# A change to a kernel

A Trainium2 kernel in raw Bass. Each change is traced through the code before it is run; then its result is given, and at the end why.

## The inputs

From the reference program:

~~~python
kernel_name = 'mk_adaln_attn_ffn_d1_seqx_r4_e64c4a'
~~~

The reference program's inputs, by name, type and shape:

~~~text
x: float32 [4, 512, 512]
fside_BxSxS_0: float32 [4, 512, 512]
cond_512: float32 [4, 128]
L0_cond_w: float32 [512]
L0_cond_u: float32 [512]
L0_attn_W_in: float32 [512, 512]
L0_attn_b_in: float32 [512]
L0_attn_W_decay: float32 [512, 512]
L0_attn_b_decay: float32 [512]
L0_attn_W_gate: float32 [512, 512]
L0_attn_b_gate: float32 [512]
L0_attn_W_out: float32 [512, 512]
L0_attn_b_out: float32 [512]
L0_attn_decay_bias: float32 [512]
L0_cond2_w: float32 [512]
L0_cond2_u: float32 [512]
L0_ffn_Wg: float32 [512, 8]
L0_ffn_w1: float32 [8, 512, 2048]
L0_ffn_w2: float32 [8, 2048, 512]
~~~

## The kernel

This version passes the check below.

~~~python
from contextlib import ExitStack
import math
import concourse.bass as bass
from concourse import mybir
F32 = mybir.dt.float32
F32R = mybir.dt.float32r
BF16 = mybir.dt.bfloat16
I32 = mybir.dt.int32
U32 = mybir.dt.uint32
ALU = mybir.AluOpType
ACT = mybir.ActivationFunctionType
AX = mybir.AxisListType
P = 128
B, T, C = 4, 512, 512
CT = C // P
TT = T // P
NE, DFF, TOPK = 8, 2048, 2
CAP = math.ceil(1.25 * B * T * TOPK / NE)
ST = CAP // P
ROW = C + NE + 1
NO_TOKEN = 1 << 20
CAPV, DEN_MIN = 30.0, 1e-8
FT = DFF // P
FC = 4
NC = FT // FC
PIECES = 2 * FC
W1C, W2C, U1C, U2C, BIN, BGATE, BOUT, BDEC, DBIAS = range(9)
GATE_TILES = [(0, e) for e in range(CT)] + [(m, e) for e in range(CT) for m in (1, 2)]
IN_PSUM = 2
Z_COPIES = len(GATE_TILES) - IN_PSUM
def first_batch(b):
    return isinstance(b, int) and b == 0
def at_least(b, n):
    return not isinstance(b, int) or b >= n
class Steps:
    def __init__(self, eng, sem, base):
        self.eng, self.sem, self.base, self.n = eng, sem, base, 0
    def mark(self, ins):
        ins.then_inc(self.sem, 1)
        self.n += 1
    def wait(self):
        self.eng.wait_ge(self.sem, self.base + self.n)
    def do(self, ins):
        self.mark(ins)
        self.wait()
def build_program(nc, x, fside, cond, w1c, u1c, W_in, b_in, W_decay, b_decay, W_gate, b_gate,
                  W_out, b_out, decay_bias, w2c, u2c, Wg, w1, w2, out):
    slots = nc.dram_tensor("slots", ((NE + 1) * CAP, ROW), F32, kind="Internal").ap()
    out_rows = out.rearrange("b t c -> (b t) c")
    with ExitStack() as ctx:
        def sb(name, shape, dt=F32):
            return ctx.enter_context(nc.sbuf_tensor(name, shape, dt))
        ident = sb("ident", [P, P])
        counts = sb("counts", [P, NE], I32)
        rows = sb("rows", [P, ST, ROW])
        with ExitStack() as conditionings:
            cond_buffers = [conditionings.enter_context(nc.sbuf_tensor(name, [P, 4, T], F32))
                            for name in ("scaled", "k_and_exp_k", "euk", "eukv", "sums_even", "sums_odd")]
        place0 = [sb(name, [P, FC, C], F32 if name[0] == "r" else F32R)
                  for name in ("raw1_0", "raw2_0", "w1h_0", "w1l_0", "w2h_0", "w2l_0")]
        load_sems = [ctx.enter_context(nc.semaphore(name)) for name in (
            "weights_in_even", "weights_in_odd", "rows_in", "weights_high", "weights_low")]
        with ExitStack() as phase:
            conditioning_and_routing(nc, phase, ident, counts, rows, cond_buffers, place0, load_sems, slots, out_rows, x, fside, cond, w1c, u1c,
                                     W_in, b_in, W_decay, b_decay, W_gate, b_gate, W_out, b_out,
                                     decay_bias, w2c, u2c, Wg, w1, w2)
        with ExitStack() as phase:
            experts(nc, phase, ident, counts, rows, place0, load_sems, slots, out_rows, w1, w2)
def load_chunk(sp, sems, raw1, raw2, w1, w2, e, c):
    sp.dma_start(raw1, w1[bass.ds(e, 1), :, c * FC * P:(c + 1) * FC * P].rearrange("o (t p) f -> p (o t) f", p=P)).then_inc(sems[c % 2], 16)
    sp.dma_start(raw2, w2[bass.ds(e, 1), c * FC * P:(c + 1) * FC * P, :].rearrange("o (t p) n -> p (o t) n", p=P)).then_inc(sems[c % 2], 16)
def load_slot_rows(sp, sem, rows, slots, e):
    sp.dma_start(rows[:], slots[bass.ds(e * CAP, CAP)].rearrange("(i p) c -> p i c", p=P)).then_inc(sem, 16)
def pieces(place):
    raw1, raw2, w1h, w1l, w2h, w2l = place
    return ([(raw1[:, n], w1h[:, n], w1l[:, n]) for n in range(CT)] +
            [(raw2[:, n], w2h[:, n], w2l[:, n]) for n in range(FC)])
def weight_high(nc, piece, s_wh):
    raw, high, _ = piece
    nc.scalar.activation(high, raw, ACT.Copy).then_inc(s_wh, 1)
def weight_low(nc, piece, s_wl):
    raw, high, low = piece
    nc.vector.tensor_tensor(low, raw, high.bitcast(F32), ALU.subtract).then_inc(s_wl, 1)
def conditioning_and_routing(nc, ctx, ident, counts, rows, cond_buffers, place0, load_sems, slots, out_rows, x, fside, cond, w1c, u1c,
                             W_in, b_in, W_decay, b_decay, W_gate, b_gate, W_out, b_out,
                             decay_bias, w2c, u2c, Wg, w1, w2):
    def sb(name, shape, dt=F32):
        return ctx.enter_context(nc.sbuf_tensor(name, shape, dt))
    def ps(name, shape, dt=F32):
        return ctx.enter_context(nc.psum_tensor(name, shape, dt))
    def sem(name):
        return ctx.enter_context(nc.semaphore(name))
    lower = sb("lower", [P, P], BF16)
    ones = sb("ones", [P, P], BF16)
    expert_no = sb("expert_no", [P, TT, NE])
    slot_base = sb("slot_base", [P, TT, NE])
    token_no = sb("token_no", [P, B * TT], U32)
    vec = sb("vec", [P, 9, CT])
    wm = sb("wm", [P, 4, CT, C])
    wg = sb("wg", [P, CT, NE])
    tf = sb("tf", [P, B])
    half_tf = sb("half_tf", [P, B])
    neg_scale = sb("neg_scale", [P, B])
    ew = sb("ew", [P, 2, CT])
    decay = sb("decay", [P, B * 2 * CT])
    one_m = sb("one_m", [P, B * 2 * CT])
    one_md2 = sb("one_md2", [P, B * 2 * CT])
    bdec = sb("bdec", [P, CT])
    x_rows = rows[:, 0:TT, 0:C]
    f_rows = sb("f_rows", [P, TT, C])
    xT = sb("xT", [P, 2, CT, T])
    kT = cond_buffers[1][:, 0:2]
    ek = cond_buffers[1][:, 2:4]
    ekv = sb("ekv", [P, 2, T])
    euk, eukv = (cond_buffers[n][:].rearrange("p (r c) t -> p r c t", r=2) for n in (2, 3))
    sums = [cond_buffers[n][:].rearrange("p (c n) t -> p c n t", c=2) for n in (4, 5)]
    scaled = cond_buffers[0][:].rearrange("p (c n) t -> p c n t", c=2)
    recip0 = sb("recip0", [P, 2, T])
    r1T = sb("r1T", [P, 2, CT, T])
    ratio2 = sb("ratio2", [P, 2, CT, T])
    sig = sb("sig", [P, CT, T])
    z_in = sb("z_in", [P, CT, T])
    z_dec = sb("z_dec", [P, CT, T])
    z_gate = sb("z_gate", [P, CT, T])
    x2_rows = sb("x2_rows", [P, TT, C])
    r2_rows = sb("r2_rows", [P, TT, ROW])
    logit = sb("logit", [P, TT, NE])
    top = sb("top", [P, TT, NE])
    top_i = sb("top_i", [P, TT, NE], U32)
    top_f = sb("top_f", [P, TT, NE])
    oh = sb("oh", [P, 2, TT, NE])
    sel = sb("sel", [P, TT, NE], BF16)
    carry = sb("carry", [P, NE], BF16)
    sel_sum = sb("sel_sum", [P, NE])
    pe_ = sb("prob", [P, TT, NE])
    psum_ = sb("prob_sum", [P, TT])
    slot_f = sb("slot_f", [P, TT, NE])
    slot_t = sb("slot_t", [P, TT, NE])
    dest_f = sb("dest_f", [P, 2, TT])
    dest = sb("dest", [P, 2, TT], U32)
    ps_f = ps("ps_f", [P, T])
    ps_x = ps("ps_x", [P, T])
    ps_mm = ps("ps_mm", [P, 3, T])
    bank = lambda e: ps_x[:] if e == 1 else ps_mm[:, (0, None, 1, 2)[e], :]
    ps_to = ps("ps_to", [P, C])
    ps_small = ps("ps_small", [P, 512])
    ps_logit = ps_small[:, 0:32].rearrange("p (i e) -> p i e", i=TT)
    ps_pos = ps_small[:, 32:64].rearrange("p (i e) -> p i e", i=TT)
    ps_count = ps_small[:, 64:72]
    ps_decay = ps("ps_decay", [P, 512])[:, 0:B * 2 * CT]
    s_vec, s_w, s_f_in, s_x_in = sem("vec_in"), sem("w_in"), sem("f_in"), sem("x_in")
    s_init, s_x2_out, s_x2_free, s_disp = sem("slots_init"), sem("x2_out"), sem("x2_rows_free"), sem("dispatched")
    s_pool_setup, s_template, s_consts = sem("pool_setup"), sem("template"), sem("consts_ready")
    s_setup_v, s_setup_a = sem("setup_dve"), sem("setup_act")
    s_f_tp, s_x_tp, s_k, s_xT = sem("f_transposed"), sem("x_transposed"), sem("k_ready"), sem("xT_ready")
    s_caps, s_ek, s_euk, s_ekv, s_eukv = sem("caps_ready"), sem("ek_ready"), sem("euk_ready"), sem("ekv_ready"), sem("eukv_ready")
    s_bwd, s_scaled, s_den, s_ln, s_rec, s_newton, s_ratio = (
        sem("bwd_done"), sem("scaled_ready"), sem("den_ready"), sem("ln_ready"), sem("recip_ready"),
        sem("newton_ready"), sem("ratio_ready"))
    s_fold, s_vt = sem("fold_steps"), sem("vectors_transposed")
    s_sig1, s_r1, s_mm, s_z, s_gates = sem("sig1_ready"), sem("r1_ready"), sem("mm_done"), sem("z_ready"), sem("gates_ready")
    s_rec_steps, s_y, s_wo, s_x2, s_sig2, s_r2 = (
        sem("recurrence_steps"), sem("y_ready"), sem("wout_done"), sem("x2_ready"), sem("sig2_ready"), sem("r2_ready"))
    s_to, s_ev_x2, s_ev_r2, s_logit = sem("rows_transposed"), sem("x2_rows_ready"), sem("r2_rows_ready"), sem("logits_done")
    s_route, s_shift, s_pexp, s_sel, s_pos, s_dest, s_count = (
        sem("route_steps"), sem("shift_ready"), sem("prob_exp"), sem("sel_ready"), sem("pos_done"), sem("dest_ready"), sem("count_done"))
    N_V = 9
    N_VEC = N_V + 1
    ROUTE_STEPS = 17 + 2 * TT
    vec_cond = z_gate[:, 0, :]
    vec_rows = z_gate[0:N_V * CT, 1, 0:P]
    block = ctx.enter_context(nc.Block())
    def col(b, c, ct):
        return bass.ds(b * (2 * CT) + (c * CT + ct), 1)
    @block.sync
    def _(sp):
        def load_f(b):
            sp.dma_start(f_rows[:], fside[bass.ds(b, 1)].rearrange("o (i p) c -> p (o i) c", p=P)).then_inc(s_f_in, 16)
        def load_x(b):
            sp.dma_start(x_rows, x[bass.ds(b, 1)].rearrange("o (i p) c -> p (o i) c", p=P)).then_inc(s_x_in, 16)
        def store(b):
            sp.wait_ge(s_ev_x2, TT * (b + 1))
            sp.dma_start(out_rows[bass.ds(b * T, T)].rearrange("(i p) c -> p i c", p=P), x2_rows[:]).then_inc(s_x2_out, 16)
            sp.wait_ge(s_x2_out, 16 * (b + 1))
            sp.sem_inc(s_x2_free, 1)
        def load_w(n):
            sp.dma_start(wm[:, n], (W_in, W_decay, W_gate, W_out)[n].rearrange("(t p) n -> p t n", p=P)).then_inc(s_w, 16)
        def clear_slots(first, last):
            for e in range(first, last):
                sp.dma_start(slots[e * CAP:(e + 1) * CAP, :].rearrange("(p i) c -> p i c", i=ST),
                             r2_rows[:, 0:1, :].to_broadcast([P, ST, ROW])).then_inc(s_init, 16)
        sp.sem_inc(s_x2_free, 1)
        sp.dma_start(vec_cond[:], cond.rearrange("b d -> (b d)").partition_broadcast(P)).then_inc(s_vec, 16)
        for n, vector in ((W1C, w1c), (W2C, w2c), (U1C, u1c), (U2C, u2c), (BIN, b_in), (BGATE, b_gate),
                          (BOUT, b_out), (BDEC, b_decay), (DBIAS, decay_bias)):
            sp.dma_start(vec_rows[n * CT:(n + 1) * CT, :], vector.rearrange("(t p) -> t p", p=P)).then_inc(s_vec, 16)
        load_f(0)
        load_x(0)
        load_w(0)
        load_w(1)
        sp.wait_ge(s_f_tp, CT)
        load_f(1)
        load_w(2)
        load_w(3)
        sp.dma_start(wg[:], Wg.rearrange("(t p) e -> p t e", p=P)).then_inc(s_w, 16)
        sp.wait_ge(s_x_tp, CT)
        load_x(1)
        sp.wait_ge(s_template, 2)
        clear_slots(1, NE // 2)
        for b in range(2, B):
            sp.wait_ge(s_f_tp, b * CT)
            load_f(b)
            sp.wait_ge(s_x_tp, b * CT)
            load_x(b)
            if b == 2:
                clear_slots(NE // 2, NE + 1)
        store(0)
        sp.wait_ge(s_f_tp, B * CT)
        load_f(B - 1)
        store(1)
        sp.wait_ge(s_ratio, B * CT)
        sp.wait_ge(s_eukv, B * CT + 1)
        load_chunk(sp, load_sems, place0[0][:], place0[1][:], w1, w2, 0, 0)
        with sp.Fori(2, B) as b:
            store(b)
        sp.wait_ge(s_x_tp, B * CT)
        sp.wait_ge(s_disp, 16 * (1 + TT * TOPK * B))
        load_slot_rows(sp, load_sems[2], rows, slots, 0)
        sp.wait_ge(s_f_in, 16 * (B + 1))
        sp.wait_ge(s_x2_out, 16 * B)
        sp.wait_ge(s_init, 16 * NE)
    @block.gpsimd
    def _(pool):
        g = nc.gpsimd
        setup = Steps(pool, s_pool_setup, 0)
        setup.mark(g.memset(ident[:], 0.0))
        setup.mark(g.memset(lower[:], 1.0))
        setup.do(g.memset(ones[:], 1.0))
        setup.mark(g.affine_select(out=ident[:], in_=ident[:], compare_op=ALU.not_equal, fill=1.0, base=0,
                                   pattern=[[-1, P]], channel_multiplier=1))
        setup.mark(g.affine_select(out=lower[:], in_=lower[:], compare_op=ALU.is_gt, fill=0.0, base=0,
                                   pattern=[[1, P]], channel_multiplier=-1))
        setup.mark(g.iota(expert_no[:], [[0, TT], [1, NE]], base=0, channel_multiplier=0,
                          allow_small_or_imprecise_dtypes=True))
        setup.mark(g.iota(slot_base[:], [[0, TT], [CAP, NE]], base=0, channel_multiplier=0,
                          allow_small_or_imprecise_dtypes=True))
        setup.mark(g.iota(token_no[:], [[P, B * TT]], base=0, channel_multiplier=1))
        g.memset(carry[:], 0.0).then_inc(s_consts, 1)
        def products(u, ct):
            r = ct % 2
            pool.wait_ge(s_ek, u + 1)
            if not isinstance(u, int) or u >= 2:
                pool.wait_ge(s_den, u - 1)
            g.tensor_tensor(ekv[:, r], ek[:, r], kT[:, r], ALU.mult).then_inc(s_ekv, 1)
            pool.wait_ge(s_euk, u + 1)
            g.tensor_tensor(eukv[:, r, 0], euk[:, r, 0], kT[:, r], ALU.mult)
            g.tensor_tensor(eukv[:, r, 1], euk[:, r, 1], kT[:, r], ALU.mult).then_inc(s_eukv, 1)
        def newton(u, ct):
            r = ct % 2
            for c in range(2):
                pool.wait_ge(s_rec, 2 * u + c + 1)
                g.tensor_tensor(sums[r][:, c, 1], sums[r][:, c, 1], recip0[:, c], ALU.mult)
                g.tensor_tensor(sums[r][:, c, 0], sums[r][:, c, 0], recip0[:, c], ALU.mult).then_inc(s_newton, 1)
        def conditioning(b):
            for s in range(CT + 1):
                if s >= 1:
                    newton(b * CT + (s - 1), s - 1)
                if s < CT:
                    products(b * CT + (s + 1), (s + 1) % CT)
        def dispatch(b):
            pool.wait_ge(s_ev_r2, TT * (b + 1))
            pool.wait_ge(s_dest, b + 1)
            pool.wait_ge(s_init, 16 * NE)
            pool.wait_ge(s_disp, 16 * (1 + TT * TOPK * b))
            pool.nop(nofuse=True)
            for i in range(TT):
                for k in range(TOPK):
                    pool.indirect_dma_start(
                        out=slots, out_offset=bass.IndirectOffsetOnAxis(ap=dest[:, k, i:i + 1], axis=0),
                        in_=r2_rows[:, i, :], in_offset=None, bounds_check=NE * CAP - 1, oob_is_err=False,
                    ).then_inc(s_disp, 16)
        products(0, 0)
        pool.wait_ge(s_template, 2)
        pool.dma_start(slots[0:CAP, :].rearrange("(p i) c -> p i c", i=ST),
                       r2_rows[:, 0:1, :].to_broadcast([P, ST, ROW])).then_inc(s_disp, 16)
        conditioning(0)
        conditioning(1)
        with pool.Fori(2, B) as b:
            conditioning(b)
            dispatch(b - 2)
        dispatch(B - 2)
        dispatch(B - 1)
        pool.wait_ge(s_disp, 16 * (1 + TT * TOPK * B))
    @block.tensor
    def _(pe):
        def transpose_f(b, ct):
            u = b * CT + ct
            if ct == 0:
                pe.wait_ge(s_f_in, 16 * (b + 1))
            if not (isinstance(u, int) and u == 0):
                pe.wait_ge(s_k, u)
            for i in range(TT):
                last = nc.tensor.transpose(ps_f[:, i * P:(i + 1) * P], f_rows[:, i, ct * P:(ct + 1) * P], ident[:])
            last.then_inc(s_f_tp, 1)
        def transpose_x(b, ct):
            if ct == 0:
                pe.wait_ge(s_x_in, 16 * (b + 1))
                if at_least(b, 2):
                    pe.wait_ge(s_x2, CT * (b - 1))
            if not (first_batch(b) and ct == 0):
                pe.wait_ge(s_xT, b * CT + ct)
            for i in range(TT):
                last = nc.tensor.transpose(ps_x[:, i * P:(i + 1) * P], x_rows[:, i, ct * P:(ct + 1) * P], ident[:])
            last.then_inc(s_x_tp, 1)
        def gate(b, k):
            m, e = GATE_TILES[k]
            if k == 0:
                pe.wait_ge(s_r1, b + 1)
            if k < 3 and at_least(b, 1):
                pe.wait_ge(s_x2, CT * (b - 1) + (1, 3, 4)[k])
            if k >= 3:
                pe.wait_ge(s_z, Z_COPIES * b + k - 2)
            for dt in range(CT):
                last = nc.tensor.matmul(ps_mm[:, k % 3, :], wm[:, m, dt, e * P:(e + 1) * P],
                                        r1T[:, bass.ds(b % 2, 1), dt, :].rearrange("p o t -> p (o t)"),
                                        start=(dt == 0), stop=(dt == CT - 1))
            last.then_inc(s_mm, 1)
        def project(b, x_done):
            for dt in range(CT):
                pe.wait_ge(s_y, CT * b + dt + 1)
                for e in range(CT):
                    if dt == 0 and e == 1:
                        pe.wait_ge(s_xT, CT * x_done)
                    if dt == 0 and e == 2:
                        pe.wait_ge(s_gates, CT * (b + 1))
                    last = nc.tensor.matmul(bank(e), wm[:, 3, dt, e * P:(e + 1) * P], z_gate[:, dt, :],
                                            start=(dt == 0), stop=(dt == CT - 1))
                    if dt == CT - 1:
                        last.then_inc(s_wo, 1)
        def x2_row(b, i):
            if i == 0:
                pe.wait_ge(s_x2, CT * (b + 1))
            else:
                pe.wait_ge(s_ev_x2, TT * b + i)
            for ct in range(CT):
                last = nc.tensor.transpose(ps_to[:, ct * P:(ct + 1) * P], z_dec[:, ct, i * P:(i + 1) * P], ident[:])
            last.then_inc(s_to, 1)
        def r2_row(b, i):
            if i == 0:
                pe.wait_ge(s_r2, b + 1)
                pe.wait_ge(s_ev_x2, TT * (b + 1))
            else:
                pe.wait_ge(s_ev_r2, TT * b + i)
            for ct in range(CT):
                last = nc.tensor.transpose(ps_to[:, ct * P:(ct + 1) * P], sig[:, ct, i * P:(i + 1) * P], ident[:])
            last.then_inc(s_to, 1)
        def logits(b):
            pe.wait_ge(s_r2, b + 1)
            for i in range(TT):
                for ct in range(CT):
                    last = nc.tensor.matmul(ps_logit[:, i, :], sig[:, ct, i * P:(i + 1) * P], wg[:, ct, :],
                                            start=(ct == 0), stop=(ct == CT - 1))
            last.then_inc(s_logit, 1)
        def places(b):
            pe.wait_ge(s_sel, b + 1)
            for i in range(TT):
                nc.tensor.matmul(ps_pos[:, i, :], lower[:], sel[:, i, :], start=True, stop=False)
                for j in range(i):
                    nc.tensor.matmul(ps_pos[:, i, :], ones[:], sel[:, j, :], start=False, stop=False)
                last = nc.tensor.matmul(ps_pos[:, i, :], ones[:], carry[:], start=False, stop=True)
            last.then_inc(s_pos, 1)
        def step(b, cond, gates, tail):
            if cond:
                transpose_f(b, 1)
            if tail:
                project(b - 2, b if cond else B)
            if cond:
                transpose_f(b, 2)
            for k in range(len(GATE_TILES)):
                if gates:
                    gate(b - 1, k)
                if tail and k < TT:
                    x2_row(b - 2, k)
                if tail and k == 5:
                    logits(b - 2)
                if tail and 5 <= k <= 8:
                    r2_row(b - 2, k - 5)
                if cond and k == 2:
                    transpose_f(b, 3)
                if cond and k == 5:
                    transpose_f(b + 1, 0)
                if cond and 6 <= k <= 9:
                    transpose_x(b, k - 6)
                if tail and k == 9:
                    places(b - 2)
        pe.wait_ge(s_pool_setup, 8)
        pe.wait_ge(s_vec, 16 * N_VEC)
        nc.tensor.transpose(ps_small[:, 0:N_V * CT], vec_rows, ident[0:N_V * CT, 0:N_V * CT]).then_inc(s_vt, 1)
        pe.wait_ge(s_consts, 2)
        transpose_f(0, 0)
        step(0, True, False, False)
        pe.wait_ge(s_w, 16 * 5)
        step(1, True, True, False)
        with pe.Fori(2, B) as b:
            step(b, True, True, True)
        step(B, False, True, True)
        step(B + 1, False, False, True)
        pe.wait_ge(s_dest, B)
        nc.tensor.matmul(ps_count, ones[:], carry[:], start=True, stop=True).then_inc(s_count, 1)
    @block.scalar
    def _(act):
        a = nc.scalar
        def copy_f(b, ct):
            u = b * CT + ct
            act.wait_ge(s_f_tp, u + 1)
            if at_least(u, 2):
                act.wait_ge(s_eukv, u - 1)
            a.activation(kT[:, ct % 2], ps_f[:], ACT.Copy).then_inc(s_k, 1)
        def copy_x(b, ct):
            act.wait_ge(s_x_tp, b * CT + ct + 1)
            if ct == 0 and at_least(b, 2):
                act.wait_ge(s_x2, CT * (b - 1))
            act.nop(nofuse=True)
            a.activation(xT[:, bass.ds(b % 2, 1), ct, :], ps_x[:].rearrange("p (o t) -> p o t", o=1),
                         ACT.Copy).then_inc(s_xT, 1)
        def exps(b, ct):
            u, r = b * CT + ct, ct % 2
            act.wait_ge(s_caps, u + 1)
            a.activation(ek[:, r], ek[:, r], ACT.Exp).then_inc(s_ek, 1)
            a.activation(euk[:, r], euk[:, r], ACT.Exp).then_inc(s_euk, 1)
        def scale(b, ct):
            u, r = b * CT + ct, ct % 2
            if at_least(u, 1):
                act.wait_ge(s_den, u)
            for c in range(2):
                act.wait_ge(s_bwd, 2 * u + c + 1)
                a.activation(scaled[:, c, :, 1:T], sums[r][:, c, :, 1:T], ACT.Copy,
                             scale=one_md2[:, col(b, c, ct)]).then_inc(s_scaled, 1)
        def first_reciprocal(b, ct):
            u, r = b * CT + ct, ct % 2
            act.wait_ge(s_den, u + 1)
            if not isinstance(b, int) or u >= 1:
                act.wait_ge(s_newton, 2 * u)
            for c in range(2):
                a.activation(recip0[:, c], sums[r][:, c, 1], ACT.Ln).then_inc(s_ln, 1)
            for c in range(2):
                act.wait_ge(s_ln, 2 * u + c + 1)
                a.activation(recip0[:, c], recip0[:, c], ACT.Exp, scale=-1.0).then_inc(s_rec, 1)
        def gate_source(k):
            m, e = GATE_TILES[k]
            return (z_in, z_dec, z_gate)[m], (vec[:, BIN, e:e + 1], bdec[:, e:e + 1], vec[:, BGATE, e:e + 1])[m], e
        def gate_sum(b, k):
            if k == 0 and at_least(b, 1):
                act.wait_ge(s_wo, CT * b)
            if k == CT and at_least(b, 1):
                act.wait_ge(s_to, 2 * TT * (b - 1) + TT)
            z, bias, e = gate_source(k)
            act.wait_ge(s_mm, 12 * b + k + 1)
            a.activation(z[:, e], ps_mm[:, k % 3, :], ACT.Identity, bias=bias).then_inc(s_z, 1)
        def inputs(b):
            act.wait_ge(s_z, Z_COPIES * b + CT)
            a.activation(z_in[:], z_in[:], ACT.Silu)
        def gate_functions(b):
            act.wait_ge(s_z, Z_COPIES * (b + 1))
            for k in range(CT, len(GATE_TILES)):
                z, bias, e = gate_source(k)
                if k < Z_COPIES:
                    last = a.activation(z[:, e], z[:, e], ACT.Sigmoid)
                else:
                    act.wait_ge(s_mm, 12 * b + k + 1)
                    last = a.activation(z[:, e], ps_mm[:, k % 3, :], ACT.Sigmoid, bias=bias)
                if GATE_TILES[k][0] == 2:
                    last.then_inc(s_gates, 1)
        def sigmoid_x(b):
            act.wait_ge(s_xT, CT * (b + 1))
            if at_least(b, 1):
                act.wait_ge(s_r1, b)
            if at_least(b, 2):
                act.wait_ge(s_to, 2 * TT * (b - 1))
            act.nop(nofuse=True)
            a.activation(sig[:], xT[:, bass.ds(b % 2, 1)].rearrange("p o c t -> p (o c) t"), ACT.Sigmoid).then_inc(s_sig1, 1)
        def sigmoid_x2(b, r1_done):
            act.wait_ge(s_x2, CT * (b + 1))
            act.wait_ge(s_r1, r1_done)
            a.activation(sig[:], z_dec[:], ACT.Sigmoid).then_inc(s_sig2, 1)
        def x2_row(b, i):
            if i == 0:
                act.wait_ge(s_x2_free, b + 1)
            act.wait_ge(s_to, 2 * TT * b + i + 1)
            a.activation(x2_rows[:, i], ps_to[:], ACT.Copy).then_inc(s_ev_x2, 1)
        def r2_row(b, i):
            if i == 0:
                act.wait_ge(s_init, 16 * NE)
                act.wait_ge(s_disp, 16 * (1 + TT * TOPK * b))
            act.wait_ge(s_to, 2 * TT * b + TT + i + 1)
            a.activation(r2_rows[:, i, 0:C], ps_to[:], ACT.Copy).then_inc(s_ev_r2, 1)
        def probabilities(b):
            act.wait_ge(s_shift, b + 1)
            a.activation(pe_[:], pe_[:], ACT.Exp).then_inc(s_pexp, 1)
        def step(b, cond, gates, tail):
            def sums_of(ks):
                if gates:
                    for k in ks:
                        gate_sum(b - 1, k)
            def unit(s):
                if cond:
                    copy_f(b if s + 1 < CT else b + 1, (s + 1) % CT)
                    if s >= 1:
                        first_reciprocal(b, s - 1)
                    scale(b, s)
                    exps(b if s + 1 < CT else b + 1, (s + 1) % CT)
            if cond:
                act.preload_act_table_set("natural_log_exp_and_others")
            unit(0)
            sums_of([0])
            if tail:
                x2_row(b - 2, 0)
            unit(1)
            sums_of([1])
            if tail:
                x2_row(b - 2, 1)
                sigmoid_x2(b - 2, b if cond else B)
                act.preload_act_table_set("natural_log_exp_and_others")
            sums_of([2])
            if tail:
                x2_row(b - 2, 2)
            if gates and not cond:
                act.wait_ge(load_sems[0], 32)
                for piece in pieces(place0):
                    weight_high(nc, piece, load_sems[3])
            unit(2)
            for k in (3, 4, 5, 6):
                sums_of([k])
                if tail and k == 3:
                    x2_row(b - 2, k)
                if tail and k >= 5:
                    r2_row(b - 2, k - 5)
            if cond:
                copy_x(b, 0)
            unit(3)
            for k in (7, 8):
                sums_of([k])
                if tail:
                    r2_row(b - 2, k - 5)
                if cond:
                    copy_x(b, k - 6)
            if tail:
                probabilities(b - 2)
            if cond:
                first_reciprocal(b, CT - 1)
            if gates:
                inputs(b - 1)
            sums_of([9])
            if cond:
                copy_x(b, CT - 1)
            if gates:
                gate_functions(b - 1)
            if cond:
                sigmoid_x(b)
        act.wait_ge(s_setup_v, 1)
        setup = Steps(act, s_setup_a, 0)
        setup.do(a.activation(ew[:], vec[:, W1C:W2C + 1, :], ACT.Exp))
        setup.do(a.activation(ew[:], ew[:], ACT.Exp, scale=-1.0))
        act.wait_ge(s_setup_v, 2)
        setup.do(a.activation(tf[:], tf[:], ACT.Sigmoid))
        act.wait_ge(s_consts, 2)
        copy_f(0, 0)
        exps(0, 0)
        step(0, True, False, False)
        step(1, True, True, False)
        with act.Fori(2, B) as b:
            step(b, True, True, True)
        step(B, False, True, True)
        step(B + 1, False, False, True)
    @block.vector
    def _(dve):
        v = nc.vector
        d0 = lambda b, c, ct, n: ps_decay[:, col(b, c, ct)].to_broadcast([P, n])
        setup = Steps(dve, s_setup_v, 0)
        dve.wait_ge(s_vt, 1)
        setup.do(v.tensor_copy(vec[:].rearrange("p n t -> p (n t)"), ps_small[:, 0:N_V * CT]))
        dve.wait_ge(s_vec, 16 * N_VEC)
        setup.mark(v.tensor_reduce(tf[:], vec_cond.rearrange("p (b d) -> p b d", b=B), AX.X, ALU.add))
        setup.mark(v.tensor_tensor(bdec[:], vec[:, BDEC], vec[:, DBIAS], ALU.add))
        dve.wait_ge(s_setup_a, 3)
        setup.mark(v.tensor_scalar(half_tf[:], tf[:], 0.5, 0.5, ALU.mult, ALU.add))
        setup.mark(v.tensor_scalar(neg_scale[:], tf[:], 0.2, 0.8, ALU.mult, ALU.add))
        setup.wait()
        setup.mark(v.tensor_scalar(neg_scale[:], neg_scale[:], -1.0, None, ALU.mult))
        for b in range(B):
            setup.mark(v.tensor_scalar(decay[:, b * 2 * CT:(b + 1) * 2 * CT], ew[:].rearrange("p c t -> p (c t)"),
                                       half_tf[:, b:b + 1], None, ALU.mult))
        setup.wait()
        setup.mark(v.tensor_copy(ps_decay, decay[:]))
        setup.mark(v.tensor_scalar(one_m[:], decay[:], -1.0, 1.0, ALU.mult, ALU.add))
        setup.wait()
        v.scalar_tensor_tensor(out=one_md2[:], in0=decay[:], scalar=1.0, in1=one_m[:], op0=ALU.add,
                               op1=ALU.mult).then_inc(s_consts, 1)
        v.memset(r2_rows[:, 0], 0.0).then_inc(s_template, 1)
        dve.wait_ge(s_template, 1)
        v.memset(r2_rows[:, 0, C + NE:ROW].bitcast(U32), NO_TOKEN).then_inc(s_template, 1)
        def caps(b, ct):
            u, r = b * CT + ct, ct % 2
            dve.wait_ge(s_k, u + 1)
            if at_least(u, 2):
                dve.wait_ge(s_den, u - 1)
            v.tensor_scalar(ek[:, r], kT[:, r], CAPV, None, ALU.min)
            for c in range(2):
                last = v.tensor_scalar(euk[:, r, c], kT[:, r], vec[:, U1C + c, ct:ct + 1], CAPV, ALU.add, ALU.min)
            last.then_inc(s_caps, 1)
        def backward(b, ct):
            u, r = b * CT + ct, ct % 2
            dve.wait_ge(s_ekv, u + 1)
            if at_least(u, 2):
                dve.wait_ge(s_ratio, u - 1)
            for c in range(2):
                v.tensor_tensor_scan(sums[r][:, c, 1, ::-1], d0(b, c, ct, T), ek[:, r, ::-1], 0.0, ALU.mult, ALU.add)
                v.tensor_tensor_scan(sums[r][:, c, 0, ::-1], d0(b, c, ct, T), ekv[:, r, ::-1], 0.0, ALU.mult, ALU.add).then_inc(s_bwd, 1)
        def fold(b, ct):
            u, r = b * CT + ct, ct % 2
            steps = Steps(dve, s_fold, 6 * u)
            for c in range(2):
                dve.wait_ge(s_scaled, 2 * u + c + 1)
                for n in range(2):
                    s = sums[r][:, c, n]
                    ins = v.tensor_tensor_scan(s[:, 1:T], d0(b, c, ct, T - 1), scaled[:, c, n, 1:T], s[:, 0:1], ALU.mult, ALU.add)
                    if n == 1:
                        steps.mark(ins)
            steps.wait()
            steps.mark(v.tensor_tensor(sums[r][:, 0, 1], sums[r][:, 0, 1], euk[:, r, 0], ALU.add))
            steps.mark(v.tensor_tensor(sums[r][:, 1, 1], sums[r][:, 1, 1], euk[:, r, 1], ALU.add))
            dve.wait_ge(s_eukv, u + 1)
            steps.mark(v.tensor_tensor(sums[r][:, 0, 0], sums[r][:, 0, 0], eukv[:, r, 0], ALU.add))
            steps.do(v.tensor_tensor(sums[r][:, 1, 0], sums[r][:, 1, 0], eukv[:, r, 1], ALU.add))
            v.tensor_scalar(sums[r][:, :, 1], sums[r][:, :, 1], DEN_MIN, None, ALU.max).then_inc(s_den, 1)
        def ratio(b, ct):
            u, r = b * CT + ct, ct % 2
            for c, dst in enumerate((r1T, ratio2)):
                dve.wait_ge(s_newton, 2 * u + c + 1)
                if ct == 0 and at_least(b, 2):
                    dve.wait_ge(*((s_mm, 12 * (b - 1)) if c == 0 else (s_r2, b - 1)))
                last = v.scalar_tensor_tensor(out=dst[:, bass.ds(b % 2, 1), ct, :],
                                              in0=sums[r][:, c, 1].rearrange("p (o t) -> p o t", o=1), scalar=2.0,
                                              in1=sums[r][:, c, 0].rearrange("p (o t) -> p o t", o=1),
                                              op0=ALU.subtract, op1=ALU.mult)
            last.then_inc(s_ratio, 1)
        def first_out(b):
            dve.wait_ge(s_sig1, b + 1)
            dve.wait_ge(s_ratio, CT * (b + 1))
            r1 = r1T[:, bass.ds(b % 2, 1)].rearrange("p o c t -> p (o c) t")
            v.scalar_tensor_tensor(out=r1, in0=r1, scalar=neg_scale[:, bass.ds(b, 1)], in1=sig[:],
                                   op0=ALU.mult, op1=ALU.mult).then_inc(s_r1, 1)
        def recurrence(b):
            steps = Steps(dve, s_rec_steps, 2 * CT * b)
            for e in range(CT):
                dve.wait_ge(s_gates, CT * b + e + 1)
                steps.do(v.scalar_tensor_tensor(out=z_in[:, e], in0=z_dec[:, e], scalar=1.0, in1=z_in[:, e],
                                                op0=ALU.subtract, op1=ALU.mult))
                steps.do(v.tensor_tensor_scan(z_in[:, e], z_dec[:, e], z_in[:, e], 0.0, ALU.mult, ALU.subtract))
                v.tensor_tensor(z_gate[:, e], z_gate[:, e], z_in[:, e], ALU.mult).then_inc(s_y, 1)
        def residual(b):
            for e in range(CT):
                dve.wait_ge(s_wo, CT * b + e + 1)
                if e == 0:
                    dve.wait_ge(s_y, CT * (b + 1))
                v.scalar_tensor_tensor(out=z_dec[:, e:e + 1], in0=bank(e).rearrange("p (o t) -> p o t", o=1), scalar=vec[:, BOUT, e:e + 1],
                                       in1=xT[:, bass.ds(b % 2, 1), e, :], op0=ALU.add, op1=ALU.add).then_inc(s_x2, 1)
        def second_out(b):
            dve.wait_ge(s_sig2, b + 1)
            v.scalar_tensor_tensor(out=sig[:], in0=ratio2[:, bass.ds(b % 2, 1)].rearrange("p o c t -> p (o c) t"),
                                   scalar=neg_scale[:, bass.ds(b, 1)], in1=sig[:],
                                   op0=ALU.mult, op1=ALU.mult).then_inc(s_r2, 1)
        bc = lambda ap: ap.to_broadcast([P, TT, NE])
        def select(b, st):
            dve.wait_ge(s_logit, b + 1)
            st.do(v.tensor_copy(logit[:], ps_logit))
            dve.nop(nofuse=True)
            for i in range(TT):
                st.mark(v.max(top[:, i], logit[:, i]))
            st.wait()
            v.tensor_tensor(pe_[:], logit[:], bc(top[:, :, 0:1]), ALU.subtract).then_inc(s_shift, 1)
            for i in range(TT):
                st.mark(v.max_index(top_i[:, i], top[:, i], logit[:, i]))
            st.wait()
            st.do(v.tensor_copy(top_f[:], top_i[:]))
            for k in range(TOPK):
                st.mark(v.tensor_tensor(oh[:, k], expert_no[:], bc(top_f[:, :, k:k + 1]), ALU.is_equal))
            st.wait()
            v.tensor_tensor(sel[:], oh[:, 0], oh[:, 1], ALU.add).then_inc(s_sel, 1)
            dve.wait_ge(s_sel, b + 1)
            st.mark(v.tensor_reduce(sel_sum[:], sel[:].rearrange("p i e -> p e i"), AX.X, ALU.add))
        def place(b, st):
            dve.wait_ge(s_ev_r2, TT * (b + 1))
            st.mark(v.tensor_copy(r2_rows[:, :, C + NE:ROW].bitcast(U32),
                                  token_no[:, bass.ds(b * TT, TT)].rearrange("p (i o) -> p i o", o=1)))
            dve.wait_ge(s_pexp, b + 1)
            st.do(v.tensor_reduce(psum_[:], pe_[:], AX.X, ALU.add))
            st.do(v.reciprocal(psum_[:], psum_[:]))
            st.mark(v.tensor_tensor(r2_rows[:, :, C:C + NE], pe_[:], bc(psum_[:].rearrange("p (i o) -> p i o", o=1)), ALU.mult))
            dve.wait_ge(s_pos, b + 1)
            st.do(v.tensor_scalar(slot_t[:], ps_pos, float(CAP), float(NO_TOKEN), ALU.is_ge, ALU.mult))
            st.do(v.tensor_tensor(slot_f[:], ps_pos, slot_t[:], ALU.add))
            st.do(v.tensor_tensor(slot_f[:], slot_f[:], slot_base[:], ALU.add))
            for k in range(TOPK):
                st.do(v.tensor_tensor(slot_t[:], slot_f[:], oh[:, k], ALU.mult))
                st.do(v.tensor_reduce(dest_f[:, k], slot_t[:], AX.X, ALU.add))
            st.do(v.tensor_tensor(carry[:], carry[:], sel_sum[:], ALU.add))
            dve.wait_ge(s_disp, 16 * (1 + TT * TOPK * b))
            v.tensor_copy(dest[:], dest_f[:]).then_inc(s_dest, 1)
            assert st.n == ROUTE_STEPS, st.n
        dve.wait_ge(s_consts, 2)
        dve.wait_ge(s_pool_setup, 8)
        def step(b, cond, gates, tail):
            st = Steps(dve, s_route, ROUTE_STEPS * (b - 2)) if tail else None
            for s in range(CT):
                if cond:
                    backward(b, s)
                    caps(b if s + 1 < CT else b + 1, (s + 1) % CT)
                if tail and s == 0:
                    residual(b - 2)
                if cond:
                    fold(b, s)
                if tail and s == 1:
                    second_out(b - 2)
                if gates and not cond and s == 1:
                    for n, piece in enumerate(pieces(place0)):
                        dve.wait_ge(load_sems[3], n + 1)
                        weight_low(nc, piece, load_sems[4])
                if tail and s == 2:
                    select(b - 2, st)
                if cond and s >= 1:
                    ratio(b, s - 1)
            if cond:
                ratio(b, CT - 1)
            if gates:
                recurrence(b - 1)
            if cond:
                first_out(b)
            if tail:
                place(b - 2, st)
        caps(0, 0)
        step(0, True, False, False)
        step(1, True, True, False)
        with dve.Fori(2, B) as b:
            step(b, True, True, True)
        step(B, False, True, True)
        step(B + 1, False, False, True)
        dve.wait_ge(s_count, 1)
        v.tensor_copy(counts[:], ps_count).then_inc(s_count, 1)
        dve.wait_ge(s_count, 2)
def experts(nc, ctx, ident, counts, rows, place0, load_sems, slots, out_rows, w1, w2):
    def sb(name, shape, dt=F32):
        return ctx.enter_context(nc.sbuf_tensor(name, shape, dt))
    def ps(name, shape, dt=F32):
        return ctx.enter_context(nc.psum_tensor(name, shape, dt))
    def sem(name):
        return ctx.enter_context(nc.semaphore(name))
    place1 = [sb(name, [P, FC, C], F32 if name[0] == "r" else F32R)
              for name in ("raw1_1", "raw2_1", "w1h_1", "w1l_1", "w2h_1", "w2l_1")]
    ring = [place0, place1]
    raw1, raw2, w1h, w1l, w2h, w2l = ([place[n] for place in ring] for n in range(6))
    xh, xl = sb("xh", [P, 2, CT, CAP], F32R), sb("xl", [P, 2, CT, CAP], F32R)
    hh, hl = sb("hh", [P, 2, CAP], F32R), sb("hl", [P, 2, CAP], F32R)
    y = sb("y", [P, ST, C])
    gate = sb("gate", [P, ST])
    token = sb("token", [P, ST], U32)
    ps_y = ps("ps_y", [P, ST, C])
    ps_h = ps("ps_h", [P, 2, 512])
    ps_t = ps("ps_t", [P, CT, P])
    s_w, (s_rows, s_wh, s_wl) = load_sems[:2], load_sems[2:]
    s_tp, s_xh, s_xl = sem("rows_transposed2"), sem("x_high"), sem("x_low")
    s_h, s_hh, s_hl, s_f = sem("hidden_done"), sem("hidden_high"), sem("hidden_low"), sem("hidden_used")
    s_y, s_ya, s_yv = sem("y_done"), sem("y_even"), sem("y_odd")
    s_gate, s_token, s_add = sem("gate_ready"), sem("token_ready"), sem("rows_added")
    s_y0 = sem("y_cleared")
    SPLIT_AT = {0: range(0, 0), 1: range(0, 3), 2: range(3, 7), 3: range(7, 8)}
    TURN_AT = {3: 0, 5: 1, 7: 2, 9: 3, 11: 4}
    HALF = P // 2
    CLASSES = range(4 * HALF, CAP + 1, HALF)
    def by_class(eng, e, body):
        count = eng.value_load(counts[0:1, bass.ds(e, 1)], min_val=0, max_val=B * T)
        def choose(classes):
            if len(classes) == 1:
                body(classes[0])
                return
            middle = (len(classes) - 1) // 2
            with eng.If(count < classes[middle] + 1):
                choose(classes[:middle + 1])
            with eng.Else():
                choose(classes[middle + 1:])
        choose(CLASSES)
    def slot_tiles(n):
        return [(i, min(P, n - i * P)) for i in range(-(-n // P))]
    def hidden_parts(f, n):
        return ((0, 0, n // 2, 1), (1, n // 2, n, 1)) if n > 512 else ((f % 2, 0, n, 2),)
    def turned(e, i):
        return ps_y[:, i, :].rearrange("p (t q) -> p t q", q=P) if isinstance(e, int) else ps_t[:]
    block = ctx.enter_context(nc.Block())
    @block.sync
    def _(sp):
        def weights(e, c):
            load_chunk(sp, s_w, raw1[c % 2][:], raw2[c % 2][:], w1, w2, e, c)
        def expert(e):
            for c in range(NC):
                if not (isinstance(e, int) and c < 2):
                    sp.wait_ge(s_wl, PIECES * (e * NC + (c - 1)))
                if not (isinstance(e, int) and c == 0):
                    weights(e, c)
                if c == 1:
                    sp.wait_ge(s_tp, ST * (e + 1))
                    sp.wait_ge(s_gate, e + 1)
                    sp.wait_ge(s_token, e + 1)
                    load_slot_rows(sp, s_rows, rows, slots, e + 1)
        expert(0)
        with sp.Fori(1, NE) as e:
            expert(e)
        sp.wait_ge(s_wl, PIECES * (NE * NC - 1))
        weights(0, 0)
        sp.wait_ge(s_w[0], 32 * (NE * NC // 2 + 1))
        sp.wait_ge(s_w[1], 32 * (NE * NC // 2))
        sp.wait_ge(s_rows, 16 * (NE + 1))
    @block.gpsimd
    def _(pool):
        nc.gpsimd.memset(y[:], 0.0).then_inc(s_y0, 1)
        def expert(e, first):
            pool.wait_ge(s_rows, 16 * (e + 1))
            if not first:
                pool.wait_ge(s_add, 16 * ST * e)
            pool.nop(nofuse=True)
            nc.gpsimd.tensor_copy(token[:], rows[:, :, C + NE:ROW].bitcast(U32).rearrange("p i o -> p (i o)")).then_inc(s_token, 1)
            pool.wait_ge(s_token, e + 1)
            pool.wait_ge(s_ya, e + 2)
            pool.wait_ge(s_yv, e + 2)
            pool.wait_ge(s_y0, 1)
            pool.nop(nofuse=True)
            for i in range(ST):
                pool.indirect_dma_start(
                    out=out_rows, out_offset=bass.IndirectOffsetOnAxis(ap=token[:, i:i + 1], axis=0),
                    in_=y[:, i, :], in_offset=None, bounds_check=B * T - 1, oob_is_err=False,
                    compute_op=ALU.add).then_inc(s_add, 16)
        expert(0, True)
        with pool.Fori(1, NE) as e:
            expert(e, False)
        pool.wait_ge(s_add, 16 * ST * NE)
    @block.tensor
    def _(pe):
        def turn(e, i):
            pe.wait_ge(s_rows, 16 * (e + 1))
            if not isinstance(e, int):
                pe.wait_ge(s_xl, ST * e + i)
            for ct in range(CT):
                last = nc.tensor.transpose(turned(e, i)[:, ct, :], rows[:, i, ct * P:(ct + 1) * P], ident[:])
            last.then_inc(s_tp, 1)
        def up(e, par, f, n):
            g = e * NC + f // FC
            if f % FC == 0:
                pe.wait_ge(s_wl, PIECES * (g + 1))
            if f == 0:
                pe.wait_ge(s_xl, ST * (e + 1))
            hidden = e * FT + f
            r, j = (f // FC) % 2, f % FC
            for k, (bank, lo, hi, signals) in enumerate(hidden_parts(f, n)):
                if n > 512:
                    pe.wait_ge(s_hl, 2 * hidden + (k + 1))
                else:
                    pe.wait_ge(s_hl, 2 * hidden + (2 if f == 0 else 0))
                for dt in range(CT):
                    wcol = slice(j * P, (j + 1) * P)
                    o = ps_h[:, bank, 0:hi - lo]
                    nc.tensor.matmul(o, w1h[r][:, dt, wcol], xh[:, par, dt, lo:hi], start=(dt == 0), stop=False)
                    nc.tensor.matmul(o, w1h[r][:, dt, wcol], xl[:, par, dt, lo:hi], start=False, stop=False)
                    last = nc.tensor.matmul(o, w1l[r][:, dt, wcol], xh[:, par, dt, lo:hi], start=False, stop=(dt == CT - 1))
                last.then_inc(s_h, signals)
        def down(e, f, n):
            if f == 0:
                pe.wait_ge(s_ya, e + 1)
                pe.wait_ge(s_yv, e + 1)
            pe.wait_ge(s_hl, 2 * (e * FT + f) + 4)
            r, j = (f // FC) % 2, f % FC
            for i, m in slot_tiles(n):
                tok = slice(i * P, i * P + m)
                nc.tensor.matmul(ps_y[0:m, i, :], hh[:, f % 2, tok], w2h[r][:, j], start=(f == 0), stop=False)
                nc.tensor.matmul(ps_y[0:m, i, :], hl[:, f % 2, tok], w2h[r][:, j], start=False, stop=False)
                last = nc.tensor.matmul(ps_y[0:m, i, :], hh[:, f % 2, tok], w2l[r][:, j], start=False, stop=(f == FT - 1))
            last.then_inc(s_y if f == FT - 1 else s_f, 1)
        for i in range(ST):
            turn(0, i)
        with pe.Fori(0, NE // 2) as pair:
            for par in range(2):
                e = pair * 2 + par
                def body(n):
                    up(e, par, 0, n)
                    for f in range(FT):
                        if f + 1 < FT:
                            up(e, par, f + 1, n)
                        if f in TURN_AT:
                            turn(e + 1, TURN_AT[f])
                        down(e, f, n)
                by_class(pe, e, body)
    @block.scalar
    def _(act):
        a = nc.scalar
        def token_high(e, par, i):
            act.wait_ge(s_tp, ST * e + i + 1)
            a.activation(xh[:, par, :, i * P:(i + 1) * P], turned(e, i), ACT.Copy).then_inc(s_xh, 1)
        act.sem_inc(s_ya, 1)
        for i in range(ST):
            token_high(0, 0, i)
        with act.Fori(0, NE // 2) as pair:
            for par in range(2):
                e = pair * 2 + par
                def body(n):
                    for f in range(FT):
                        hidden = e * FT + f
                        if f >= 2:
                            act.wait_ge(s_f, e * (FT - 1) + (f - 1))
                        for k, (bank, lo, hi, signals) in enumerate(hidden_parts(f, n)):
                            act.wait_ge(s_h, 2 * hidden + (k + signals))
                            a.activation(hh[:, f % 2, lo:hi], ps_h[:, bank, 0:hi - lo], ACT.Relu).then_inc(s_hh, signals)
                        c = f // FC
                        for q in SPLIT_AT[f % FC]:
                            if q == 0 and c > 0:
                                act.wait_ge(s_f, e * (FT - 1) + c * FC)
                            if q == 0:
                                act.wait_ge(s_w[(c + 1) % 2], 32 * (e * (NC // 2) + ((c + 1) // 2 + 1)))
                            weight_high(nc, pieces(ring[(c + 1) % 2])[q], s_wh)
                        if f in TURN_AT:
                            token_high(e + 1, 1 - par, TURN_AT[f])
                    act.wait_ge(s_y, e + 1)
                    act.wait_ge(s_gate, e + 1)
                    act.wait_ge(s_y0, 1)
                    act.wait_ge(s_token, e + 1)
                    for i, m in slot_tiles(n)[0::2]:
                        last = a.activation(y[0:m, i], ps_y[0:m, i, :], ACT.Copy, scale=gate[0:m, i:i + 1])
                    last.then_inc(s_ya, 1)
                by_class(act, e, body)
    @block.vector
    def _(dve):
        v = nc.vector
        def token_low(e, par, i):
            dve.wait_ge(s_xh, ST * e + i + 1)
            s = slice(i * P, (i + 1) * P)
            v.tensor_tensor(xl[:, par, :, s], turned(e, i), xh[:, par, :, s].bitcast(F32), ALU.subtract).then_inc(s_xl, 1)
        dve.sem_inc(s_hl, 2)
        dve.sem_inc(s_yv, 1)
        for i in range(ST):
            token_low(0, 0, i)
        with dve.Fori(0, NE // 2) as pair:
            for par in range(2):
                e = pair * 2 + par
                dve.wait_ge(s_rows, 16 * (e + 1))
                dve.wait_ge(s_ya, e + 1)
                dve.wait_ge(s_yv, e + 1)
                v.tensor_copy(gate[:], rows[:, :, bass.ds(e + C, 1)].rearrange("p i o -> p (i o)")).then_inc(s_gate, 1)
                def body(n):
                    for f in range(FT):
                        for k, (bank, lo, hi, signals) in enumerate(hidden_parts(f, n)):
                            dve.wait_ge(s_hh, 2 * (e * FT + f) + (k + signals))
                            v.scalar_tensor_tensor(out=hl[:, f % 2, lo:hi], in0=ps_h[:, bank, 0:hi - lo], scalar=0.0,
                                                   in1=hh[:, f % 2, lo:hi].bitcast(F32), op0=ALU.max,
                                                   op1=ALU.subtract).then_inc(s_hl, signals)
                        c = f // FC
                        for q in SPLIT_AT[f % FC]:
                            dve.wait_ge(s_wh, PIECES * (e * NC + (c + 1)) + q + 1)
                            weight_low(nc, pieces(ring[(c + 1) % 2])[q], s_wl)
                        if f in TURN_AT:
                            token_low(e + 1, 1 - par, TURN_AT[f])
                    dve.wait_ge(s_y, e + 1)
                    dve.wait_ge(s_gate, e + 1)
                    dve.wait_ge(s_y0, 1)
                    dve.wait_ge(s_token, e + 1)
                    for i, m in slot_tiles(n)[1::2]:
                        last = v.tensor_scalar(y[0:m, i], ps_y[0:m, i, :], gate[0:m, i:i + 1], None, ALU.mult)
                    last.then_inc(s_yv, 1)
                by_class(dve, e, body)
_INS = ["x", "fside_BxSxS_0", "cond_512", "L0_cond_w", "L0_cond_u", "L0_attn_W_in", "L0_attn_b_in",
        "L0_attn_W_decay", "L0_attn_b_decay", "L0_attn_W_gate", "L0_attn_b_gate", "L0_attn_W_out",
        "L0_attn_b_out", "L0_attn_decay_bias", "L0_cond2_w", "L0_cond2_u", "L0_ffn_Wg", "L0_ffn_w1", "L0_ffn_w2"]
def kernel(**inputs):
    import numpy as _np
    import concourse.bacc as _bacc
    from concourse import mybir as _mybir
    from concourse.bass_utils import run_bass_kernel_spmd as _run
    nc = _bacc.Bacc("TRN2", target_bir_lowering=False, num_devices=1)
    arrays, args = {}, []
    for name in _INS:
        a = _np.ascontiguousarray(inputs[name])
        arrays[f"in_{name}_dram"] = a
        args.append(nc.dram_tensor(f"in_{name}_dram", a.shape, _mybir.dt.from_np(a.dtype), kind="ExternalInput").ap())
    args.append(nc.dram_tensor("out_0_dram", (B, T, C), _mybir.dt.float32, kind="ExternalOutput").ap())
    build_program(nc, *args)
    r = _run(nc, [arrays], core_ids=[0])
    return r.results[0]["out_0_dram"]
~~~

## The check

Each version is built for the chip and then run in the instruction-level simulator with its race detector on. The run must end, and the outputs must be finite and agree with the reference within bounds. A version can fail by a data race, a semaphore race, a deadlock, NaN or inf, wrong values, a read of memory that it has not written, or a refusal by the build. The simulator fills memory that was never written with NaN and refuses most reads of bytes that still belong to an earlier tile.

## Change 1, to the kernel above

~~~diff
--- before.py
+++ after.py
@@ -157,6 +157,7 @@
     s_bwd, s_scaled, s_den, s_ln, s_rec, s_newton, s_ratio = (
         sem("bwd_done"), sem("scaled_ready"), sem("den_ready"), sem("ln_ready"), sem("recip_ready"),
         sem("newton_ready"), sem("ratio_ready"))
+    s_own = sem("numerator_own_term")
     s_fold, s_vt = sem("fold_steps"), sem("vectors_transposed")
     s_sig1, s_r1, s_mm, s_z, s_gates = sem("sig1_ready"), sem("r1_ready"), sem("mm_done"), sem("z_ready"), sem("gates_ready")
     s_rec_steps, s_y, s_wo, s_x2, s_sig2, s_r2 = (
@@ -257,8 +258,13 @@
             g.tensor_tensor(eukv[:, r, 1], euk[:, r, 1], kT[:, r], ALU.mult).then_inc(s_eukv, 1)
         def newton(u, ct):
             r = ct % 2
+            pool.wait_ge(s_den, u + 1)
+            pool.wait_ge(s_eukv, u + 1)
+            for c in range(2):
+                g.tensor_tensor(sums[r][:, c, 0], sums[r][:, c, 0], eukv[:, r, c], ALU.add).then_inc(s_own, 1)
             for c in range(2):
                 pool.wait_ge(s_rec, 2 * u + c + 1)
+                pool.wait_ge(s_own, 2 * u + c + 1)
                 g.tensor_tensor(sums[r][:, c, 1], sums[r][:, c, 1], recip0[:, c], ALU.mult)
                 g.tensor_tensor(sums[r][:, c, 0], sums[r][:, c, 0], recip0[:, c], ALU.mult).then_inc(s_newton, 1)
         def conditioning(b):
@@ -618,7 +624,7 @@
                 v.tensor_tensor_scan(sums[r][:, c, 0, ::-1], d0(b, c, ct, T), ekv[:, r, ::-1], 0.0, ALU.mult, ALU.add).then_inc(s_bwd, 1)
         def fold(b, ct):
             u, r = b * CT + ct, ct % 2
-            steps = Steps(dve, s_fold, 6 * u)
+            steps = Steps(dve, s_fold, 4 * u)
             for c in range(2):
                 dve.wait_ge(s_scaled, 2 * u + c + 1)
                 for n in range(2):
@@ -629,9 +635,7 @@
             steps.wait()
             steps.mark(v.tensor_tensor(sums[r][:, 0, 1], sums[r][:, 0, 1], euk[:, r, 0], ALU.add))
             steps.mark(v.tensor_tensor(sums[r][:, 1, 1], sums[r][:, 1, 1], euk[:, r, 1], ALU.add))
-            dve.wait_ge(s_eukv, u + 1)
-            steps.mark(v.tensor_tensor(sums[r][:, 0, 0], sums[r][:, 0, 0], eukv[:, r, 0], ALU.add))
-            steps.do(v.tensor_tensor(sums[r][:, 1, 0], sums[r][:, 1, 0], eukv[:, r, 1], ALU.add))
+            steps.wait()
             v.tensor_scalar(sums[r][:, :, 1], sums[r][:, :, 1], DEN_MIN, None, ALU.max).then_inc(s_den, 1)
         def ratio(b, ct):
             u, r = b * CT + ct, ct % 2
~~~

### Trace

1. The hunks, in order.
   - Hunk 1 adds one semaphore, `s_own`.
   - Hunk 2 gives Pool's `newton` waits on `s_den` and `s_eukv`, two adds of `eukv[:, r, c]` into `sums[r][:, c, 0]` that each increment `s_own`, and a wait on `s_own` before the multiplies.
   - Hunk 3 changes the `s_fold` base from `6 * u` to `4 * u`.
   - Hunk 4 removes DVE's `s_eukv` wait and both numerator adds, and puts `steps.wait()` before the `DEN_MIN` max.

2. `s_fold` count. Per unit the marks are two `n == 1` scans and two denominator adds, four in all.
   - u=0: base 0, waits at 2 and 4.
   - u=7: base 28, waits at 30 and 32.
   - u=15: base 60, waits at 62 and 64.
   Each wait names the total of all marks issued so far on the one engine that increments, so no other increment can meet it.

3. `s_own` count. `newton` runs once per u from 0 to 15 and adds two each time.
   - u=0 waits at 1 and 2.
   - u=9 (inside the Fori, b=2, s=2) waits at 19 and 20.
   - u=15 waits at 31 and 32.
   Pool both increments and waits, and the final total 32 is awaited. One more name is small beside the 256 semaphores on the core, of which some are reserved.

4. Is the numerator complete when Pool adds to it? DVE issues scan(c,0) then scan(c,1) for c=0 and then c=1; the last numerator scan precedes the marked c=1, n=1 scan. Pool's `pool.wait_ge(s_den, u + 1)` needs the later max, issued after `steps.wait()` saw both marked scans. VectorE is a strict FIFO, so the unmarked numerator scans are done. The max touches `sums[r][:, :, 1]` and the own-term add touches `[:, c, 0]`, which are disjoint. ACT's `scale` read of both n finished before the fold scans, by `s_scaled`.

5. Is `eukv` complete for the add? `products(u)` increments `s_eukv` on its second multiply, giving u+1. The new `pool.wait_ge(s_eukv, u + 1)` waits for exactly that completion. The first multiply sits ahead of it over the same partitions and cores.

6. Same-engine read after write on Pool: the add writes `sums[r][:, c, 0]`, and the multiply reads it after `pool.wait_ge(s_own, 2 * u + c + 1)`. For c=0 the threshold is 2u+1, which only the c=0 add can be first to supply. The Trainium skill's warning about consecutive Pool instructions is met by an actual semaphore wait here.

7. Does `products(u+2)` overwrite `eukv[:, r]` too early? The reader is now Pool. In `conditioning`, s=1 runs newton(0) then products(2); s=3 at b=3 runs newton(14) then products(16). Between them Pool has waited on `s_own` for both adds, so the write comes after the reads.

8. The removed DVE wait on `s_eukv` also protected `euk`: may `caps(u)` overwrite `euk[:, r]` while Pool's products(u-2) still reads it? `caps(u)` waits `s_k >= u + 1`. The matching `copy_f(u)` on ACT waits `s_eukv >= u - 1`, which is products(u-2) finished. For u=2 that is `s_eukv >= 1`; for u=16 it is 15. The chain stays complete without the deleted line. `kT` uses the same `copy_f` wait.

9. `euk` as read by DVE's denominator adds: ACT issues exps(u) before scale(u), and DVE waits `s_scaled`. The old `s_eukv` wait came after these adds, so it never served them.

10. `ekv` reuse: products(u) waits `s_den >= u - 1`, and backward(u-2) lies before that max on DVE. `sums[r]` reuse: backward(u) waits `s_ratio >= u - 1`; ratio follows `s_newton`, whose multiply follows the own add. `recip0` still waits `s_newton`.

11. Could it deadlock? newton(u) needs fold(u), which needs `s_scaled` and the backward scans, hence ekv(u) from products(u). Pool issues products(u+1) before newton(u), and products(u+1) needs `s_den >= u`, exps(u+1) and caps(u+1); DVE issues caps(u+1) before fold(u). Fold now needs less of Pool. The old `s_rec` wait already implied `s_den >= u + 1`, so no cycle appears.

12. Handover of `place0`: SP waits `s_ratio >= 16` and `s_eukv >= 17`. The last add on u=15 precedes `s_newton` 31 and 32 and then ratio(15), so the weight splits that wait for this load cannot overwrite `eukv` or `sums` early.

13. Values and legality: all operands are SBUF F32 `[P, T]`, allowed on GPSIMD. The numerator gets the same add before the same multiply; the denominator still gets its add, then its max. The final increments of every changed semaphore are awaited.

14. Nothing open remains. The riskiest access is `caps` rewriting `euk` after DVE lost its `s_eukv` wait; `act.wait_ge(s_eukv, u - 1)` in `copy_f`, carried by `s_k`, closes it. The forecast is a pass.

Verdict before the run: it passes the check (chance of passing: 92 in 100).

### Result

The version passed the check.

## Why change 1 passed

A near version failed with a data race:

~~~text
RaceCondition: Single-core race (core 0)
READ(eukv) without proper synchronization with prior op WRITE(eukv) which is Pool instruction #16, but this READ is only synchronized with Pool instructions through #15.
Prior Instruction I-151 :  PL TensorTensor wait:S[euk_ready]>=1 out=[dt.float32@eukv_set:[[2048, 128], [1, 512]]] in=[dt.float32@euk_set:[[2048, 128], [1, 512]], dt.float32@k_and_exp_k_set:[[2048, 128], [1, 512]]] op=AluOpType.mult 
[cut]
~~~

From that version to this one:

~~~diff
--- before.py
+++ after.py
@@ -260,4 +260,5 @@
             r = ct % 2
             pool.wait_ge(s_den, u + 1)
+            pool.wait_ge(s_eukv, u + 1)
             for c in range(2):
                 g.tensor_tensor(sums[r][:, c, 0], sums[r][:, c, 0], eukv[:, r, c], ALU.add).then_inc(s_own, 1)
~~~

The easiest break is Pool's new add, which reads `eukv[:, r, c]` that Pool itself wrote in `products`. Program order stands between them, but the checker asks for a completion wait. `pool.wait_ge(s_eukv, u + 1)` supplies it: `products(u)` raises `s_eukv` to u+1 on its second `eukv` multiply, so both halves are complete.

The near version lacks only that line. Its `pool.wait_ge(s_den, u + 1)` reaches back through DVE's `ekv` scans to Pool's `ekv` multiply. It says nothing of the `eukv` multiplies, since DVE's fold no longer waits on `s_eukv`. The message fits: the read is synchronized "through #15", while the write, I-151, is #16. I-151 waits for `euk_ready` >= 1 and writes the first half of `eukv`, likely for u=0, c=0. #15 is likely the `ekv` multiply.

In the original kernel DVE did these adds behind `dve.wait_ge(s_eukv, u + 1)`. The rule comes from the message. The GPSIMD page requires a completion wait where a different core wrote the partitions; here both operands start at the same partition, so harm on the chip from the near version is unlikely, and was not run.

The other new dependence, add to multiply, is closed by `pool.wait_ge(s_own, 2 * u + c + 1)`.

The trace in hindsight. The forecast was right. Step 5 decided it: it names `pool.wait_ge(s_eukv, u + 1)` as the line that completes both `eukv` writes before the add, and the near run confirms that the line is needed. Step 6 does the same for `s_own`. The counts recompute: `s_fold` ends at 64 and `s_own` at 32; u=9 waits at 19 and 20; newton(14) precedes products(16). Step 8 holds too, since `copy_f` waits for `s_eukv` >= u-1 before `s_k` releases `caps(u)`. Step 14 ranked the `euk` rewrite as riskiest, whereas the near run shows the fragile access to be the `eukv` read. The pass settles for the checker the doubts on `euk` reuse, deadlock and the `place0` handover.

To carry over. When an operation moves to the engine that produced its operand, check that a wait or an explicit drain covers that producer's completion, as the wait on its own semaphore does here: a wait through a third engine may cover only earlier instructions, especially if the same change removed that engine's wait.
